# A change to a kernel

A Trainium2 kernel in Tile for eight cores. Each change is traced through the code before it is run; then its result is given, and at the end why.

## The inputs

From the reference program:

~~~python
kernel_name = 'mk_cond_seq_d2_seqx_r2_0f648b'
~~~

The reference program's inputs, by name, type and shape, before any split over the cores:

~~~text
x: bfloat16 [8, 512, 512]
fside_BxS_0: bfloat16 [8, 512]
cond_1024: bfloat16 [8, 512]
L0_cond_Wq: bfloat16 [512, 512]
L0_cond_bq: bfloat16 [512]
L0_cond_Wk: bfloat16 [512, 512]
L0_cond_bk: bfloat16 [512]
L0_cond_Wv: bfloat16 [512, 512]
L0_cond_bv: bfloat16 [512]
L0_cond_W1: bfloat16 [512, 2048]
L0_cond_b1: bfloat16 [2048]
L0_cond_W2: bfloat16 [2048, 512]
L0_cond_b2: bfloat16 [512]
L0_cond_Wc: bfloat16 [1024, 3072]
L0_cond_bc: bfloat16 [3072]
L0_cond_ln1_g: bfloat16 [512]
L0_cond_ln1_b: bfloat16 [512]
L0_cond_ln2_g: bfloat16 [512]
L0_cond_ln2_b: bfloat16 [512]
L1_cond_norm1_g: bfloat16 [512]
L1_cond_norm1_b: bfloat16 [512]
L1_cond_Wq: bfloat16 [512, 512]
L1_cond_Wk: bfloat16 [512, 512]
L1_cond_Wv: bfloat16 [512, 512]
L1_cond_Wo: bfloat16 [512, 512]
L1_cond_norm2_g: bfloat16 [512]
L1_cond_norm2_b: bfloat16 [512]
L1_cond_W1: bfloat16 [512, 2048]
L1_cond_W2: bfloat16 [2048, 512]
L1_cond_ada_W: bfloat16 [512, 3072]
L1_cond_ada_b: bfloat16 [3072]
~~~

## The kernel

This version passes the check below.

~~~python
import numpy as np
import ml_dtypes
from concourse import bass, mybir
from concourse.replica_groups import get_cc_xor_peer_info
AF = mybir.ActivationFunctionType
ALU = mybir.AluOpType
AX = mybir.AxisListType
BF = mybir.dt.bfloat16
F32 = mybir.dt.float32
I32 = mybir.dt.int32
ALL = ("core_a", "core_b", "hbm")
GROUPS = [list(range(8))]
EPS = 1e-5
def input_shard_spec():
    return {
        "x": (ALL, None, None),
        "L0_cond_Wc": (None, ALL),
        "L0_cond_bc": (ALL,),
        "L1_cond_ada_W": (None, ALL),
        "L1_cond_ada_b": (ALL,),
    }
def _constants():
    ident = np.eye(128, dtype=np.float32)
    rot = np.zeros((128, 128), np.float32)
    for h in range(4):
        for j in range(16):
            rot[32 * h + 2 * j + 1, 32 * h + j] = -1.0
            rot[32 * h + 2 * j, 32 * h + 16 + j] = 1.0
    inv = 1.0 / 10000.0 ** (np.arange(0, 32, 2, dtype=np.float32) / 32)
    fr = np.outer(np.arange(512, dtype=np.float32), inv)
    emb = np.concatenate([fr, fr], -1)
    cos = np.tile(np.cos(emb).T, (4, 1))
    sin = np.tile(np.sin(emb).T, (4, 1))
    sel = np.zeros((2, 128, 128), np.float32)
    one = np.zeros((2, 128, 32), np.float32)
    blk = np.zeros((128, 32), np.float32)
    for e in range(2):
        one[e, :, 16 * e:16 * e + 16] = 1.0
        for h in range(4):
            sel[e, 32 * h + 16 * e, 32 * h:32 * h + 32] = 1.0
    for h in range(4):
        blk[32 * h:32 * h + 32, 8 * h:8 * h + 8] = 1.0
    return np.concatenate([ident, rot, cos, sin, sel[0], sel[1], one[0], one[1], blk], 1).astype(ml_dtypes.bfloat16)
def kernel(tc, ins, outs):
    nc = tc.nc
    out = outs[0]
    V, S, G, T = nc.vector, nc.scalar, nc.gpsimd, nc.tensor
    from contextlib import ExitStack
    with ExitStack() as es:
        wp = es.enter_context(tc.sbuf_pool(name="wp", bufs=1))
        ap_ = es.enter_context(tc.sbuf_pool(name="ap", bufs=1))
        rp = es.enter_context(tc.sbuf_pool(name="rp", bufs=2))
        pp = es.enter_context(tc.psum_pool(name="pp", bufs=1))
        ps2 = es.enter_context(tc.psum_pool(name="ps2", bufs=2))
        mmn = [0]
        def mm_tile(dt=F32, shape=(128, 512), n=4):
            mmn[0] += 1
            return pp.tile(list(shape), dt, name=f"mm{mmn[0] % n}")
        cst = wp.tile([128, 1632], BF, name="cst")
        tcr = wp.tile([16, 512], BF, name="tcr")
        wc = wp.tile([128, 8, 384], BF, name="wc")
        ada = wp.tile([128, 4, 384], BF, name="ada")
        xin = wp.tile([128, 4, 512], BF, name="xin")
        b2row = wp.tile([1, 512], BF, name="b2row")
        cdr = nc.inline_tensor(_constants(), name="kconst")
        def wtile(name, kt, n, tag=None):
            return wp.tile([128, kt, n], BF, name=tag or "w_" + name)
        def wload(t, name, eng, step=None):
            kt = t.shape[1]
            src = ins[name][:, :].rearrange("(k p) n -> p k n", p=128)
            step = step or kt
            for a in range(0, kt, step):
                eng.dma_start(t[:, a:a + step, :], src[:, a:a + step, :])
            return t
        wz = ap_.tile([128, 640], BF, name="wz")
        V.memset(wz[:], 0.0)
        wzp = mm_tile()
        for i in range(9):
            T.matmul(wzp[:], wz[:, 0:128], wz[:, 128:640], start=True, stop=True)
        nc.sync.dma_start(tcr[0:8, :], ins["fside_BxS_0"][:, :])
        nc.scalar.dma_start(tcr[8:16, :], ins["cond_1024"][:, :])
        nc.sync.dma_start(cst[:, 0:128], cdr[:, 0:128])
        voff = {}
        def vload(names, nm, eng):
            rows = sum(ins[n].shape[0] // 128 for n in names)
            t = wp.tile([rows, 128], BF, name="vr" + nm)
            r = 0
            for n in names:
                k = ins[n].shape[0] // 128
                voff[n] = (nm, r)
                eng.dma_start(t[r:r + k, :], ins[n][:].rearrange("(k p) -> k p", p=128))
                r += k
            return t
        vra = vload(["L0_cond_bc", "L0_cond_ln1_g", "L0_cond_ln1_b", "L0_cond_bq", "L0_cond_bv"], "a", nc.gpsimd)
        xv = ins["x"][0, :, :].rearrange("(t p) d -> p t d", p=128)
        wcv = ins["L0_cond_Wc"][:, :].rearrange("(k p) n -> p k n", p=128)
        nc.scalar.dma_start(xin[:, 0:2, :], xv[:, 0:2, :])
        wq0 = wload(wtile("L0_cond_Wq", 4, 512), "L0_cond_Wq", nc.sync, 2)
        nc.scalar.dma_start(wc[:, 0:2, :], wcv[:, 0:2, :])
        nc.scalar.dma_start(wc[:, 2:4, :], wcv[:, 2:4, :])
        nc.sync.dma_start(wc[:, 4:6, :], wcv[:, 4:6, :])
        nc.sync.dma_start(wc[:, 6:8, :], wcv[:, 6:8, :])
        wk0 = wload(wtile("L0_cond_Wk", 4, 512), "L0_cond_Wk", nc.sync, 2)
        nc.sync.dma_start(xin[:, 2:4, :], xv[:, 2:4, :])
        wv0 = wload(wtile("L0_cond_Wv", 4, 512), "L0_cond_Wv", nc.sync, 1)
        wload(ada, "L1_cond_ada_W", nc.sync, 1)
        vrb = vload(["L1_cond_ada_b", "L0_cond_ln2_g", "L0_cond_ln2_b", "L1_cond_norm1_g", "L1_cond_norm1_b",
                     "L1_cond_norm2_g", "L1_cond_norm2_b", "L0_cond_b1"], "b", nc.sync)
        nc.sync.dma_start(b2row[:], ins["L0_cond_b2"][:].unsqueeze(0))
        w10 = wload(wtile("L0_cond_W1", 4, 2048), "L0_cond_W1", nc.sync, 1)
        nc.sync.dma_start(cst[:, 128:1632], cdr[:, 128:1632])
        w20 = wload(wtile("L0_cond_W2", 16, 512), "L0_cond_W2", nc.sync, 4)
        wq1 = wload(wtile("L1_cond_Wq", 4, 512, "w_L0_cond_Wq"), "L1_cond_Wq", nc.sync)
        wk1 = wload(wtile("L1_cond_Wk", 4, 512, "w_L0_cond_Wk"), "L1_cond_Wk", nc.sync)
        wv1 = wload(wtile("L1_cond_Wv", 4, 512, "w_L0_cond_Wv"), "L1_cond_Wv", nc.sync)
        wo1 = wload(wtile("L1_cond_Wo", 4, 512, "wc"), "L1_cond_Wo", nc.sync)
        w21 = wload(wtile("L1_cond_W2", 16, 512), "L1_cond_W2", nc.sync, 4)
        w11 = wload(wtile("L1_cond_W1", 4, 2048), "L1_cond_W1", nc.sync, 1)
        ident = cst[:, 0:128]
        rotm = cst[:, 128:256]
        cosT = cst[:, 256:768]
        sinT = cst[:, 768:1280]
        sel = [cst[:, 1280:1408], cst[:, 1408:1536]]
        onesel = [cst[:, 1536:1568], cst[:, 1568:1600]]
        blk = cst[:, 1600:1632]
        ones = ap_.tile([64, 128], BF, name="ones")
        G.memset(ones[:], 1.0)
        tcp = mm_tile(BF, (128, 4, 16))
        for i in range(4):
            T.transpose(tcp[:, i, :], tcr[:, 128 * i:128 * i + 128], ident[0:16, 0:16])
        tcT = ap_.tile([128, 4, 16], BF, name="tcT")
        V.tensor_copy(tcT[:], tcp[:])
        vcols = {}
        def vtrans(vr, nm):
            rows = vr.shape[0]
            vps = mm_tile(BF, (128, rows))
            T.transpose(vps[:], vr[:], ident[0:rows, 0:rows])
            vcols[nm] = ap_.tile([128, rows], F32, name="vcol" + nm)
            V.tensor_copy(vcols[nm][:], vps[:])
        def vc(name, k=4):
            nm, r = voff[name]
            return vcols[nm][:, r:r + k]
        def exchange(cps, bias, l):
            ccm = ap_.tile([128, 8, 3], F32, name=f"ccm{l}")
            V.tensor_tensor(ccm[:], cps[:].rearrange("p n b -> p b n"),
                            bias.unsqueeze(1).to_broadcast([128, 8, 3]), ALU.add)
            cca = ap_.tile([128, 8, 3], F32, name=f"cca{l}")
            with tc.collective(replica_groups=GROUPS, shared_outs=[cca[:]], sems=1) as cc:
                (recv,) = cc.sems
                inc = cc.remote_dma_broadcast_einops(cca[:], ccm[:], remote_sem=recv,
                                                     rearrange="R P S F -> S P R F")
                cc.wait_inc(recv, inc, acquire=[cca[:]])
            return cca
        cnds = {}
        def chunk(l, i):
            return cnds[l][:].rearrange("p s n -> p (s n)")[:, 4 * i:4 * i + 4]
        def affine(l, gi, bi, gname, bname, nm):
            ab = ap_.tile([128, 2, 4], F32, name="ab_" + nm)
            sc = ap_.tile([128, 4], F32, name="sc_" + nm)
            V.tensor_scalar(sc[:], chunk(l, gi), 1.0, None, ALU.add)
            V.scalar_tensor_tensor(ab[:, 0, :], sc[:], 0.0625, vc(gname), ALU.mult, ALU.mult)
            V.tensor_tensor(ab[:, 1, :], sc[:], vc(bname), ALU.mult)
            V.tensor_tensor(ab[:, 1, :], ab[:, 1, :], chunk(l, bi), ALU.add)
            return ab
        def ln_begin():
            return rp.tile([128, 2, 2, 6], F32, name="st", bufs=3)
        def ln_end(st, nch, xs):
            mv = rp.tile([128, 2, 2], F32, name="mv")
            for t in range(2):
                V.bn_aggr(mv[:, t, :], st[:, t, 0:nch, :].rearrange("p a b -> p (a b)"))
            vh = rp.tile([128, 2], F32, name="vh")
            y = rp.tile([128, 2], F32, name="y")
            t1 = rp.tile([128, 2], F32, name="t1")
            V.tensor_scalar(vh[:], mv[:, :, 1], EPS, None, ALU.add)
            V.tensor_scalar(y[:].bitcast(I32), vh[:].bitcast(I32), -0.5, float(0x5F3759DF), ALU.mult, ALU.add)
            for c in (3.0, 12.0):
                V.tensor_tensor(t1[:], y[:], y[:], ALU.mult)
                V.tensor_tensor(t1[:], t1[:], vh[:], ALU.mult)
                V.scalar_tensor_tensor(y[:], t1[:], c, y[:], ALU.subtract, ALU.mult)
            zs = []
            for t in range(2):
                z = rp.tile([128, 512], BF, name="z", bufs=4)
                V.tensor_scalar(z[:], xs[t], mv[:, t, 0:1], y[:, t:t + 1], ALU.subtract, ALU.mult)
                zs.append(z)
            return zs
        def to_feat(zs, ab, dst, hh, n=4):
            for u in range(2):
                tp = mm_tile(BF, (128, 2, 256), n)
                for t in range(2):
                    for i in range(2):
                        T.transpose(tp[:, i, 128 * t:128 * t + 128],
                                    zs[t][:, 128 * (2 * u + i):128 * (2 * u + i) + 128], ident)
                for i in range(2):
                    f = 2 * u + i
                    d = dst[:, f, 256 * hh:256 * hh + 256]
                    if u == 0 or n < 4:
                        V.tensor_scalar(d, tp[:, i, :], ab[:, 0, f:f + 1], ab[:, 1, f:f + 1], ALU.mult, ALU.add)
                    else:
                        S.activation(d, tp[:, i, :], AF.Identity, bias=ab[:, 1, f:f + 1], scale=ab[:, 0, f:f + 1])
        def bcast(col, nm):
            cb = rp.tile([128, 4], BF, name="cb")
            V.tensor_copy(cb[:], col)
            bp = mm_tile()
            for i in range(4):
                T.matmul(bp[:, 128 * i:128 * i + 128], cb[:, i:i + 1].to_broadcast([128, 128]), ident,
                         start=True, stop=True)
            t = ap_.tile([128, 512], BF, name=nm)
            S.copy(t[:], bp[:])
            return t
        def ln1(hh):
            st = ln_begin()
            for t in range(2):
                V.bn_stats(st[:, t, 0, :], xin[:, 2 * hh + t, :])
            return ln_end(st, 1, [xin[:, 2 * hh + t, :] for t in range(2)])
        def wtrans(w, nm):
            wt = ap_.tile([128, 4, 512], BF, name=nm)
            for j in range(4):
                tp = mm_tile(BF, (128, 4, 128))
                for i in range(4):
                    T.transpose(tp[:, i, :], w[:, i, 128 * j:128 * j + 128], ident)
                (V.tensor_copy if j % 2 == 0 else S.copy)(wt[:, j, :], tp[:].rearrange("p a b -> p (a b)"))
            return wt
        zsa = ln1(0)
        wqT = wtrans(wq0, "wqT")
        vtrans(vra, "a")
        cps = mm_tile(F32, (128, 3, 8))
        for n in range(3):
            for k in range(8):
                T.matmul(cps[:, n, :], wc[:, k, 128 * n:128 * n + 128],
                         tcT[:, k % 4, (0 if k < 4 else 8):(8 if k < 4 else 16)],
                         start=k == 0, stop=k == 7)
        cnds[0] = exchange(cps, vc("L0_cond_bc", 3), 0)
        wkT = wtrans(wk0, "wkT")
        bqc = ap_.tile([128, 4], BF, name="bqc")
        V.tensor_copy(bqc[:], vc("L0_cond_bq"))
        zsb = ln1(1)
        mw = ap_.tile([128, 4, 512], BF, name="mw")
        hT = ap_.tile([128, 4, 512], BF, name="hT")
        sc0 = 1.0 / float(np.sqrt(np.float32(512)))
        def mstep(i):
            mp = mm_tile()
            for j in range(4):
                T.matmul(mp[:], wqT[:, j, 128 * i:128 * i + 128], wkT[:, j, :], start=j == 0, stop=j == 3)
            (V.tensor_copy if i % 2 == 0 else S.copy)(mw[:, i, :], mp[:])
        mstep(0)
        ab1 = affine(0, 1, 2, "L0_cond_ln1_g", "L0_cond_ln1_b", "l0a")
        to_feat(zsa, ab1, hT, 0)
        mstep(1)
        mstep(2)
        mstep(3)
        to_feat(zsb, ab1, hT, 1)
        up = mm_tile(F32, (128, 4))
        for i in range(4):
            for j in range(4):
                T.matmul(up[:, i:i + 1], wkT[:, j, 128 * i:128 * i + 128], bqc[:, j:j + 1],
                         start=j == 0, stop=j == 3)
        uc = ap_.tile([128, 4], F32, name="uc")
        V.tensor_scalar(uc[:], up[:], sc0, None, ALU.mult)
        gT = ap_.tile([128, 4, 512], BF, name="gT")
        for i in range(4):
            gp = mm_tile()
            for j in range(4):
                T.matmul(gp[:], mw[:, j, 128 * i:128 * i + 128], hT[:, j, :], start=j == 0, stop=j == 3)
            if i % 2 == 0:
                V.tensor_scalar(gT[:, i, :], gp[:], sc0, uc[:, i:i + 1], ALU.mult, ALU.add)
            else:
                S.activation(gT[:, i, :], gp[:], AF.Identity, bias=uc[:, i:i + 1], scale=sc0)
        a1b = bcast(chunk(0, 0), "a1b")
        abv = rp.tile([128, 4], F32, name="abv")
        V.tensor_tensor(abv[:], chunk(0, 0), vc("L0_cond_bv"), ALU.mult)
        abvb = bcast(abv[:], "abvb")
        xb = [ap_.tile([128, 512], F32, name=f"xb{t}") for t in range(4)]
        for t in range(4):
            G.tensor_tensor(xb[t][:], xin[:, t, :], abvb[:], ALU.add)
        rinv = ap_.tile([128, 4], F32, name="rinv")
        v0 = ap_.tile([128, 4, 512], BF, name="v0")
        prs = []
        def l0_scores(t):
            sp = mm_tile()
            for j in range(4):
                T.matmul(sp[:], gT[:, j, 128 * t:128 * t + 128], hT[:, j, :], start=j == 0, stop=j == 3)
            nm = rp.tile([128, 1], F32, name="nm")
            V.reduce_max(nm[:], sp[:], axis=AX.X, negate=True)
            pr = rp.tile([128, 512], BF, name="pr", bufs=4)
            rs = rp.tile([128, 1], F32, name="rs")
            S.activation(pr[:], sp[:], AF.Exp, bias=nm[:], accum_out=rs[:])
            V.reciprocal(rinv[:, t:t + 1], rs[:])
            prs.append(pr)
        def l0_v(t):
            vp = ps2.tile([128, 512], F32, name="s2")
            for j in range(4):
                T.matmul(vp[:], hT[:, j, 128 * t:128 * t + 128], wv0[:, j, :], start=j == 0, stop=j == 3)
            V.tensor_tensor(v0[:, t, :], vp[:], a1b[:], ALU.mult)
        pTs = []
        def l0_pt(t):
            tp = mm_tile(BF, (128, 4, 128))
            for k in range(4):
                T.transpose(tp[:, k, :], prs[t][:, 128 * k:128 * k + 128], ident)
            pT = ap_.tile([128, 4, 128], BF, name=f"pT{t}")
            S.copy(pT[:], tp[:])
            pTs.append(pT)
        def l0_pv(hh):
            st = ln_begin()
            for t in (2 * hh, 2 * hh + 1):
                op = mm_tile()
                for k in range(4):
                    T.matmul(op[:], pTs[t][:, k, :], v0[:, k, :], start=k == 0, stop=k == 3)
                V.scalar_tensor_tensor(xb[t][:], op[:], rinv[:, t:t + 1], xb[t][:], ALU.mult, ALU.add)
                V.bn_stats(st[:, t % 2, 0, :], xb[t][:])
            return ln_end(st, 1, [xb[2 * hh + t][:] for t in range(2)])
        l0_v(0)
        l0_scores(0)
        l0_v(1)
        l0_scores(1)
        l0_v(2)
        l0_v(3)
        l0_pt(0)
        l0_pt(1)
        vtrans(vrb, "b")
        ab2 = affine(0, 4, 5, "L0_cond_ln2_g", "L0_cond_ln2_b", "l0b")
        h2T = ap_.tile([128, 4, 512], BF, name="h2T")
        zsa = l0_pv(0)
        l0_scores(2)
        l0_scores(3)
        gdum = ap_.tile([128, 1], F32, name="gdum")
        S.activation(gdum[:], prs[3][:, 0:1], AF.Gelu)
        l0_pt(2)
        l0_pt(3)
        zsb = l0_pv(1)
        a2b = bcast(chunk(0, 3), "a2b")
        to_feat(zsa, ab2, h2T, 0)
        th = ap_.tile([128, 4, 8], F32, name="th")
        S.activation(th[:], tcT[:, :, 8:16], AF.Tanh, scale=0.5)
        V.tensor_scalar(th[:], th[:], 0.5, 0.5, ALU.mult, ALU.add)
        sil = ap_.tile([128, 4, 8], BF, name="sil")
        V.tensor_tensor(sil[:], th[:], tcT[:, :, 8:16], ALU.mult)
        cps1 = mm_tile(F32, (128, 3, 8))
        for n in range(3):
            for k in range(4):
                T.matmul(cps1[:, n, :], ada[:, k, 128 * n:128 * n + 128], sil[:, k, :],
                         start=k == 0, stop=k == 3)
        cnds[1] = exchange(cps1, vc("L1_cond_ada_b", 3), 1)
        h1T = ap_.tile([128, 16, 512], BF, name="h1T")
        nb1, b1o = voff["L0_cond_b1"]
        def mlp1(w, src, hh, bias):
            for f4 in range(4):
                fp = ps2.tile([128, 4, 256], F32, name="s2")
                for q in range(4):
                    f = 4 * f4 + q
                    for j in range(4):
                        T.matmul(fp[:, q, :], w[:, j, 128 * f:128 * f + 128], src[:, j, 256 * hh:256 * hh + 256],
                                 start=j == 0, stop=j == 3)
                    if bias:
                        S.activation(h1T[:, f, 256 * hh:256 * hh + 256], fp[:, q, :], AF.Gelu,
                                     bias=vcols[nb1][:, b1o + f:b1o + f + 1])
                if not bias:
                    S.activation(h1T[:, 4 * f4:4 * f4 + 4, 256 * hh:256 * hh + 256], fp[:], AF.Gelu)
        mlp1(w10, h2T, 0, True)
        to_feat(zsb, ab2, h2T, 1)
        mlp1(w10, h2T, 1, True)
        ab3 = affine(1, 1, 0, "L1_cond_norm1_g", "L1_cond_norm1_b", "l1a")
        ab4 = affine(1, 4, 3, "L1_cond_norm2_g", "L1_cond_norm2_b", "l1b")
        gm1 = bcast(chunk(1, 2), "gm1")
        gm2 = bcast(chunk(1, 5), "gm2")
        for k in range(4):
            G.tensor_tensor(wo1[:, k, :], wo1[:, k, :], gm1[:], ALU.mult)
        for k in range(16):
            G.tensor_tensor(w21[:, k, :], w21[:, k, :], gm2[:], ALU.mult)
        xnT = ap_.tile([128, 4, 512], BF, name="wqT")
        edum = ap_.tile([128, 1], F32, name="edum")
        v1 = ap_.tile([128, 4, 512], BF, name="wkT")
        attT = ap_.tile([128, 4, 512], BF, name="mw")
        qrT = ap_.tile([128, 4, 512], BF, name="hT")
        krT = ap_.tile([128, 4, 512], BF, name="gT")
        safe = ap_.tile([128, 9], F32, name="safe")
        sc1 = float(32 ** -0.5)
        LIM = 40.0 / sc1
        A, B, ALLC = slice(0, 256), slice(256, 512), slice(0, 512)
        def l0_mlp2(hh):
            st = ln_begin()
            for t in (2 * hh, 2 * hh + 1):
                op = mm_tile()
                T.matmul(op[:], ones[0:1, :], b2row[:], start=True, stop=False)
                for f in range(16):
                    T.matmul(op[:], h1T[:, f, 128 * t:128 * t + 128], w20[:, f, :], start=False, stop=f == 15)
                gb = rp.tile([128, 512], BF, name="gb")
                for c in range(2):
                    cs = slice(256 * c, 256 * c + 256)
                    S.activation(gb[:, cs], op[:, cs], AF.Gelu)
                    V.tensor_tensor(gb[:, cs], gb[:, cs], a2b[:, cs], ALU.mult)
                    V.tensor_tensor(xb[t][:, cs], gb[:, cs], xb[t][:, cs], ALU.add)
                    V.bn_stats(st[:, t % 2, c, :], xb[t][:, cs])
            if hh == 1:
                S.activation(edum[:], gb[:, 511:512], AF.Exp, scale=0.0)
            return ln_end(st, 2, [xb[2 * hh + t][:] for t in range(2)])
        NB = [4]
        def proj(w, g, cs, eng, dst=None):
            n = cs.stop - cs.start
            qp = mm_tile(F32, (128, n), NB[0])
            for j in range(4):
                T.matmul(qp[:], w[:, j, 128 * g:128 * g + 128], xnT[:, j, cs], start=j == 0, stop=j == 3)
            qb = dst
            if qb is None:
                qb = rp.tile([128, n], BF, name="qb", bufs=5)
                o = qb[:]
            else:
                o = qb[:, cs]
            (S.copy if eng is S else V.tensor_copy)(o, qp[:])
            return qb
        def rot(qb, dst, cs, eng):
            n = cs.stop - cs.start
            rpp = mm_tile(F32, (128, n), NB[0])
            T.matmul(rpp[:], rotm, qb[:], start=True, stop=True)
            ta = rp.tile([128, n], BF, name="ta", bufs=3)
            tb = rp.tile([128, n], BF, name="tb", bufs=3)
            V.tensor_tensor(ta[:], qb[:], cosT[:, cs], ALU.mult)
            V.tensor_tensor(tb[:], rpp[:], sinT[:, cs], ALU.mult)
            eng.tensor_tensor(dst[:, cs], ta[:], tb[:], ALU.add)
        def square(qb, eng):
            sq = rp.tile([128, qb.shape[1]], BF, name="sq", bufs=3)
            if eng is S:
                S.activation(sq[:], qb[:], AF.Square)
            else:
                eng.tensor_tensor(sq[:], qb[:], qb[:], ALU.mult)
            return sq
        nqs = {}
        fls = {}
        def norms(key, sqs):
            n = max(sq.shape[1] for sq in sqs)
            m = 32 * len(sqs)
            nq = mm_tile(F32, (128, n), NB[0])
            for e, sq in enumerate(sqs):
                w = sq.shape[1]
                for c in range(0, n, w):
                    T.matmul(nq[32 * e:32 * e + 32, c:c + w], blk, sq[:], start=True, stop=True,
                             tile_position=(0, 32 * e))
            mx = rp.tile([m, 1], F32, name=f"mx{m}")
            V.reduce_max(mx[:], nq[0:m, :], axis=AX.X)
            fl = rp.tile([m, 1], BF, name=f"fl{key}", bufs=1)
            V.tensor_scalar(fl[:], mx[:], LIM, None, ALU.is_gt)
            fls[key] = fl
            nqs[key] = nq
        def guard(key, keys, col):
            nq = nqs[key]
            for i, k in enumerate(keys):
                f = fls[k]
                T.matmul(nq[:, 0:1], ones[0:f.shape[0], :], f[:], start=i == 0, stop=i == len(keys) - 1)
            V.tensor_scalar(safe[:, col:col + 1], nq[:, 0:1], 0.5, sc1, ALU.is_lt, ALU.mult)
        def vproj(t):
            vp = ps2.tile([128, 512], F32, name="s2")
            for j in range(4):
                T.matmul(vp[:], xnT[:, j, 128 * t:128 * t + 128], wv1[:, j, :], start=j == 0, stop=j == 3)
            S.copy(v1[:, t, :], vp[:])
        class St:
            pass
        H = [St(), St()]
        for h_ in H:
            h_.ps = {}
        last = St()
        def scores(hh, g, kp):
            qs = B if hh else A
            scol = 8 if (hh, g, kp) == (0, 0, 0) else 4 * hh + g
            pes = []
            for pr in range(2):
                sp = ps2.tile([128, 2, 2, 256], F32, name="s2")
                for kk in range(2):
                    k = 2 * kp + kk
                    for hl in range(2):
                        h = 2 * pr + hl
                        T.matmul(sp[:, hl, kk, :], krT[32 * h:32 * h + 32, g, 128 * k:128 * k + 128],
                                 qrT[32 * h:32 * h + 32, g, qs], start=True, stop=True)
                pe = rp.tile([128, 2, 2, 256], BF, name="pe", bufs=4)
                S.activation(pe[:], sp[:], AF.Exp, scale=safe[:, scol:scol + 1])
                pes.append(pe)
            last.pe = pes[1]
            return pes
        def pvsum(hh, g, kp, pes):
            e = g % 2
            hf = H[hh]
            if kp == 0:
                hf.pv = pp.tile([128, 256], F32, name="mm2")
                if e == 0:
                    hf.sm = pp.tile([128, 256], F32, name="mm3")
            for kk in range(2):
                k = 2 * kp + kk
                for h in range(4):
                    T.matmul(hf.pv[32 * h:32 * h + 32, :], v1[:, k, 128 * g + 32 * h:128 * g + 32 * h + 32],
                             pes[h // 2][:, h % 2, kk, :], start=k == 0, stop=k == 3, tile_position=(0, 32 * h))
                for h in range(4):
                    T.matmul(hf.sm[32 * h:32 * h + 32, :], onesel[e], pes[h // 2][:, h % 2, kk, :],
                             start=k == 0 and e == 0, stop=k == 3 and e == 1, tile_position=(0, 32 * h))
            if kp == 1:
                pvs = rp.tile([128, 256], F32, name="pvs", bufs=4)
                V.tensor_copy(pvs[:], hf.pv[:])
                hf.ps[g] = pvs
                if e == 1:
                    hf.sms = rp.tile([128, 256], F32, name="sms")
                    V.tensor_copy(hf.sms[:], hf.sm[:])
        def normalise(hh, p):
            hf = H[hh]
            qs = B if hh else A
            rib = rp.tile([128, 256], BF, name="rib")
            with nc.allow_low_precision(reason="softmax normaliser feeds a bf16 product"):
                V.reciprocal(rib[:], hf.sms[:])
            for gg in (2 * p, 2 * p + 1):
                bc = mm_tile(F32, (128, 256), 2)
                T.matmul(bc[:], sel[gg % 2], rib[:], start=True, stop=True)
                V.tensor_tensor(attT[:, gg, qs], hf.ps[gg][:], bc[:], ALU.mult)
        def wo(st, t, n):
            op = mm_tile(n=n)
            for g in range(4):
                T.matmul(op[:], attT[:, g, 128 * t:128 * t + 128], wo1[:, g, :], start=g == 0, stop=g == 3)
            for c in range(2):
                cs = slice(256 * c, 256 * c + 256)
                V.tensor_tensor(xb[t][:, cs], op[:, cs], xb[t][:, cs], ALU.add)
                V.bn_stats(st[:, t % 2, c, :], xb[t][:, cs])
        zs = l0_mlp2(0)
        to_feat(zs, ab3, xnT, 0)
        zs = l0_mlp2(1)
        def qtile(n=512):
            return rp.tile([128, n], BF, name=f"qb{n}", bufs=3)
        kb, qb = {}, {}
        qa, ka = proj(wq1, 0, A, S), proj(wk1, 0, A, S)
        sqa = [square(qa, S), square(ka, S)]
        vproj(0)
        rot(qa, qrT[:, 0, :], A, V)
        rot(ka, krT[:, 0, :], A, V)
        vproj(1)
        kb[1] = qtile()
        qb[1] = proj(wq1, 1, A, S)
        proj(wk1, 1, A, S, kb[1])
        norms("a", sqa)
        guard("a", ["a"], 8)
        to_feat(zs, ab3, xnT, 1)
        P = {}
        sqs = {}
        def SC(hh, g, kp):
            P[hh, g, kp] = scores(hh, g, kp)
        def PV(hh, g, kp):
            pvsum(hh, g, kp, P.pop((hh, g, kp)))
        def pKQ(g):
            kb[g] = proj(wk1, g, ALLC, V, qtile())
            qb[g] = proj(wq1, g, A, S)
        def sqKQ(g, eng):
            sqs[g] = [square(kb[g], eng), square(qb[g], eng)]
        def rKQ(g):
            rot(kb[g], krT[:, g, :], ALLC, G)
            rot(qb[g], qrT[:, g, :], A, G)
        def nKQ(g):
            norms(f"k{g}", sqs[g])
        def gKQ(g):
            guard(f"k{g}", [f"k{g}"], g)
        def pQB(g):
            qb[g] = proj(wq1, g, B, V)
            sqs[g] = [square(qb[g], G)]
        def rQB(g):
            rot(qb[g], qrT[:, g, :], B, G)
        def nQB(g):
            norms(f"q{g}", sqs[g])
        def gQB(g):
            guard(f"q{g}", [f"q{g}"] + ([f"k{g}"] if g else ["a", "b"]), 4 + g)
        SC(0, 0, 0)
        kb0 = proj(wk1, 0, B, V)
        sqb = [square(kb0, S)]
        proj(wk1, 1, B, S, kb[1])
        rot(kb0, krT[:, 0, :], B, V)
        norms("b", sqb)
        vproj(2)
        guard("b", ["a", "b"], 0)
        SC(0, 0, 1)
        sqKQ(1, S)
        rKQ(1)
        NB[0] = 2
        vproj(3)
        nKQ(1)
        pKQ(2)
        sqKQ(2, G)
        gKQ(1)
        pre = rp.tile([128, 16, 256], BF, name="pre", bufs=1)
        lnA = St()
        def mlp1a(f2):
            fp = mm_tile(F32, (128, 2, 256), 2)
            for q in range(2):
                f = 2 * f2 + q
                for j in range(4):
                    T.matmul(fp[:, q, :], w11[:, j, 128 * f:128 * f + 128], h2T[:, j, 0:256],
                             start=j == 0, stop=j == 3)
            V.tensor_copy(pre[:, 2 * f2:2 * f2 + 2, :], fp[:])
        def W(t):
            if t == 0:
                lnA.st = ln_begin()
            wo(lnA.st, t, 2)
            if t == 1:
                lnA.zs = ln_end(lnA.st, 2, [xb[0][:], xb[1][:]])
        PV(0, 0, 0)
        rKQ(2)
        SC(0, 1, 0)
        PV(0, 0, 1)
        nKQ(2)
        SC(0, 1, 1)
        pKQ(3)
        sqKQ(3, G)
        PV(0, 1, 0)
        gKQ(2)
        SC(0, 2, 0)
        rKQ(3)
        PV(0, 1, 1)
        nKQ(3)
        SC(0, 2, 1)
        normalise(0, 0)
        PV(0, 2, 0)
        gKQ(3)
        pQB(0)
        SC(0, 3, 0)
        PV(0, 2, 1)
        rQB(0)
        pQB(1)
        SC(0, 3, 1)
        nQB(0)
        PV(0, 3, 0)
        rQB(1)
        gQB(0)
        SC(1, 0, 0)
        nQB(1)
        PV(0, 3, 1)
        pQB(2)
        SC(1, 0, 1)
        normalise(0, 1)
        gQB(1)
        PV(1, 0, 0)
        W(0)
        SC(1, 1, 0)
        PV(1, 0, 1)
        W(1)
        rQB(2)
        SC(1, 1, 1)
        nQB(2)
        PV(1, 1, 0)
        pQB(3)
        gQB(2)
        SC(1, 2, 0)
        PV(1, 1, 1)
        rQB(3)
        to_feat(lnA.zs, ab4, h2T, 0, 2)
        nQB(3)
        SC(1, 2, 1)
        gQB(3)
        mlp1a(0)
        PV(1, 2, 0)
        SC(1, 3, 0)
        normalise(1, 0)
        mlp1a(1)
        PV(1, 2, 1)
        mlp1a(2)
        SC(1, 3, 1)
        mlp1a(3)
        PV(1, 3, 0)
        mlp1a(4)
        mlp1a(5)
        PV(1, 3, 1)
        mlp1a(6)
        mlp1a(7)
        one1 = ap_.tile([128, 1], F32, name="one1")
        S.activation(one1[:], last.pe[:, 1, 1, 255:256], AF.Identity, scale=0.0, bias=1.0)
        for f4 in range(4):
            S.activation(h1T[:, 4 * f4:4 * f4 + 4, 0:256], pre[:, 4 * f4:4 * f4 + 4, :], AF.Gelu, scale=one1[:])
        normalise(1, 1)
        st = ln_begin()
        wo(st, 2, 4)
        wo(st, 3, 4)
        zs = ln_end(st, 2, [xb[2][:], xb[3][:]])
        def route(arm, r):
            me = arm.logical - arm.logical % 8 + r
            return get_cc_xor_peer_info(me, r, node_id_4=arm.node_id_4)
        evs = [w[:].rearrange("p k n -> p (k n)").rearrange("p (t r f) -> p t r f", t=2, r=8) for w in (w10, w20)]
        def gather(cc, i, t, cs):
            every = evs[t // 2][:, t % 2, :, cs]
            for arm in tc.SwitchCoreId([mybir.EngineType.Pool], n=128):
                r = arm.logical % 8
                if r == 0:
                    total = sum(bin(route(arm, q).peer_dma_mask).count("1") for q in range(1, 8))
                    if i == 0:
                        cc.wait_entry_barrier(synchronizes=evs)
                    cc.wait_inc(cc.sems[i], total, acquire=[every])
                else:
                    to = route(arm, r)
                    cc.remote_dma(every[:, r, :], every[:, 0, :], remote_sem=cc.sems[i], pid=to.peer_pid,
                                  routing_id=to.peer_routing_id, dma_engine_mask=to.peer_dma_mask)
            nc.sync.dma_start(out[:, 128 * t:128 * t + 128, cs].rearrange("r p f -> p r f"), every)
        def mlp2(cc, t, cs, i):
            n = cs.stop - cs.start
            op = mm_tile(F32, (128, n))
            for f in range(16):
                T.matmul(op[:], h1T[:, f, 128 * t:128 * t + 128], w21[:, f, cs], start=f == 0, stop=f == 15)
            V.tensor_tensor(evs[t // 2][:, t % 2, 0, cs], op[:], xb[t][:, cs], ALU.add)
            gather(cc, i, t, cs)
        with tc.collective(replica_groups=GROUPS, shared_outs=evs, sems=5) as cc:
            mlp2(cc, 0, ALLC, 0)
            mlp2(cc, 1, ALLC, 1)
            to_feat(zs, ab4, h2T, 1)
            mlp1(w11, h2T, 1, False)
            mlp2(cc, 2, ALLC, 2)
            mlp2(cc, 3, A, 3)
            mlp2(cc, 3, B, 4)
~~~

## The check

Each version is built for the chip and then run in the instruction-level simulator with its race detector on. The run must end, and the outputs must be finite and agree with the reference within bounds. A version can fail by a data race, a semaphore race, a deadlock, NaN or inf, wrong values, a read of memory that it has not written, or a refusal by the build. The simulator fills memory that was never written with NaN and refuses most reads of bytes that still belong to an earlier tile. Tile gives a tile its slot at its first write; tiles of one tag take their slots in the order in which the code first writes them, while other ready work may be reordered; a deadlock over slots is found when the kernel is built.

## Change 1, to the kernel above

~~~diff
--- before.py
+++ after.py
@@ -53,6 +53,8 @@
         pp = es.enter_context(tc.psum_pool(name="pp", bufs=1))
         ps2 = es.enter_context(tc.psum_pool(name="ps2", bufs=2))
         mmn = [0]
+        EN = mybir.EngineType
+        es.enter_context(tc.manual_schedule(engines={EN.PE, EN.Activation}))
         def mm_tile(dt=F32, shape=(128, 512), n=4):
             mmn[0] += 1
             return pp.tile(list(shape), dt, name=f"mm{mmn[0] % n}")
@@ -74,9 +76,11 @@
             return t
         wz = ap_.tile([128, 640], BF, name="wz")
         V.memset(wz[:], 0.0)
-        wzp = mm_tile()
-        for i in range(9):
-            T.matmul(wzp[:], wz[:, 0:128], wz[:, 128:640], start=True, stop=True)
+        def warm(n):
+            wzp = ps2.tile([128, 512], F32, name="s2")
+            for i in range(n):
+                T.matmul(wzp[:], wz[:, 0:128], wz[:, 128:640], start=True, stop=True)
+        warm(8)
         nc.sync.dma_start(tcr[0:8, :], ins["fside_BxS_0"][:, :])
         nc.scalar.dma_start(tcr[8:16, :], ins["cond_1024"][:, :])
         nc.sync.dma_start(cst[:, 0:128], cdr[:, 0:128])
@@ -125,11 +129,6 @@
         blk = cst[:, 1600:1632]
         ones = ap_.tile([64, 128], BF, name="ones")
         G.memset(ones[:], 1.0)
-        tcp = mm_tile(BF, (128, 4, 16))
-        for i in range(4):
-            T.transpose(tcp[:, i, :], tcr[:, 128 * i:128 * i + 128], ident[0:16, 0:16])
-        tcT = ap_.tile([128, 4, 16], BF, name="tcT")
-        V.tensor_copy(tcT[:], tcp[:])
         vcols = {}
         def vtrans(vr, nm):
             rows = vr.shape[0]
@@ -220,7 +219,15 @@
                     T.transpose(tp[:, i, :], w[:, i, 128 * j:128 * j + 128], ident)
                 (V.tensor_copy if j % 2 == 0 else S.copy)(wt[:, j, :], tp[:].rearrange("p a b -> p (a b)"))
             return wt
+        man = ExitStack()
+        man.enter_context(tc.manual_schedule(engines={EN.DVE}))
         zsa = ln1(0)
+        tcp = mm_tile(BF, (128, 4, 16))
+        for i in range(4):
+            T.transpose(tcp[:, i, :], tcr[:, 128 * i:128 * i + 128], ident[0:16, 0:16])
+        tcT = ap_.tile([128, 4, 16], BF, name="tcT")
+        V.tensor_copy(tcT[:], tcp[:])
+        warm(4)
         wqT = wtrans(wq0, "wqT")
         vtrans(vra, "a")
         cps = mm_tile(F32, (128, 3, 8))
@@ -230,25 +237,29 @@
                          tcT[:, k % 4, (0 if k < 4 else 8):(8 if k < 4 else 16)],
                          start=k == 0, stop=k == 7)
         cnds[0] = exchange(cps, vc("L0_cond_bc", 3), 0)
-        wkT = wtrans(wk0, "wkT")
         bqc = ap_.tile([128, 4], BF, name="bqc")
         V.tensor_copy(bqc[:], vc("L0_cond_bq"))
-        zsb = ln1(1)
+        warm(2)
+        wkT = wtrans(wk0, "wkT")
         mw = ap_.tile([128, 4, 512], BF, name="mw")
         hT = ap_.tile([128, 4, 512], BF, name="hT")
         sc0 = 1.0 / float(np.sqrt(np.float32(512)))
         def mstep(i):
-            mp = mm_tile()
+            mp = ps2.tile([128, 512], F32, name="s2")
             for j in range(4):
                 T.matmul(mp[:], wqT[:, j, 128 * i:128 * i + 128], wkT[:, j, :], start=j == 0, stop=j == 3)
-            (V.tensor_copy if i % 2 == 0 else S.copy)(mw[:, i, :], mp[:])
+            S.copy(mw[:, i, :], mp[:])
         mstep(0)
+        stb = ln_begin()
+        for t in range(2):
+            V.bn_stats(stb[:, t, 0, :], xin[:, 2 + t, :])
         ab1 = affine(0, 1, 2, "L0_cond_ln1_g", "L0_cond_ln1_b", "l0a")
+        mstep(1)
         to_feat(zsa, ab1, hT, 0)
-        mstep(1)
+        zsb = ln_end(stb, 1, [xin[:, 2 + t, :] for t in range(2)])
         mstep(2)
+        a1b = bcast(chunk(0, 0), "a1b")
         mstep(3)
-        to_feat(zsb, ab1, hT, 1)
         up = mm_tile(F32, (128, 4))
         for i in range(4):
             for j in range(4):
@@ -256,6 +267,16 @@
                          start=j == 0, stop=j == 3)
         uc = ap_.tile([128, 4], F32, name="uc")
         V.tensor_scalar(uc[:], up[:], sc0, None, ALU.mult)
+        v0 = ap_.tile([128, 4, 512], BF, name="v0")
+        def l0_v(t):
+            vp = ps2.tile([128, 512], F32, name="s2")
+            for j in range(4):
+                T.matmul(vp[:], hT[:, j, 128 * t:128 * t + 128], wv0[:, j, :], start=j == 0, stop=j == 3)
+            V.tensor_tensor(v0[:, t, :], vp[:], a1b[:], ALU.mult)
+        l0_v(0)
+        to_feat(zsb, ab1, hT, 1)
+        man.close()
+        l0_v(1)
         gT = ap_.tile([128, 4, 512], BF, name="gT")
         for i in range(4):
             gp = mm_tile()
@@ -265,7 +286,6 @@
                 V.tensor_scalar(gT[:, i, :], gp[:], sc0, uc[:, i:i + 1], ALU.mult, ALU.add)
             else:
                 S.activation(gT[:, i, :], gp[:], AF.Identity, bias=uc[:, i:i + 1], scale=sc0)
-        a1b = bcast(chunk(0, 0), "a1b")
         abv = rp.tile([128, 4], F32, name="abv")
         V.tensor_tensor(abv[:], chunk(0, 0), vc("L0_cond_bv"), ALU.mult)
         abvb = bcast(abv[:], "abvb")
@@ -273,7 +293,6 @@
         for t in range(4):
             G.tensor_tensor(xb[t][:], xin[:, t, :], abvb[:], ALU.add)
         rinv = ap_.tile([128, 4], F32, name="rinv")
-        v0 = ap_.tile([128, 4, 512], BF, name="v0")
         prs = []
         def l0_scores(t):
             sp = mm_tile()
@@ -286,11 +305,11 @@
             S.activation(pr[:], sp[:], AF.Exp, bias=nm[:], accum_out=rs[:])
             V.reciprocal(rinv[:, t:t + 1], rs[:])
             prs.append(pr)
-        def l0_v(t):
-            vp = ps2.tile([128, 512], F32, name="s2")
-            for j in range(4):
-                T.matmul(vp[:], hT[:, j, 128 * t:128 * t + 128], wv0[:, j, :], start=j == 0, stop=j == 3)
-            V.tensor_tensor(v0[:, t, :], vp[:], a1b[:], ALU.mult)
+        th = ap_.tile([128, 4, 8], F32, name="th")
+        S.activation(th[:], tcT[:, :, 8:16], AF.Tanh, scale=0.5)
+        V.tensor_scalar(th[:], th[:], 0.5, 0.5, ALU.mult, ALU.add)
+        sil = ap_.tile([128, 4, 8], BF, name="sil")
+        V.tensor_tensor(sil[:], th[:], tcT[:, :, 8:16], ALU.mult)
         pTs = []
         def l0_pt(t):
             tp = mm_tile(BF, (128, 4, 128))
@@ -308,9 +327,7 @@
                 V.scalar_tensor_tensor(xb[t][:], op[:], rinv[:, t:t + 1], xb[t][:], ALU.mult, ALU.add)
                 V.bn_stats(st[:, t % 2, 0, :], xb[t][:])
             return ln_end(st, 1, [xb[2 * hh + t][:] for t in range(2)])
-        l0_v(0)
         l0_scores(0)
-        l0_v(1)
         l0_scores(1)
         l0_v(2)
         l0_v(3)
@@ -329,11 +346,6 @@
         zsb = l0_pv(1)
         a2b = bcast(chunk(0, 3), "a2b")
         to_feat(zsa, ab2, h2T, 0)
-        th = ap_.tile([128, 4, 8], F32, name="th")
-        S.activation(th[:], tcT[:, :, 8:16], AF.Tanh, scale=0.5)
-        V.tensor_scalar(th[:], th[:], 0.5, 0.5, ALU.mult, ALU.add)
-        sil = ap_.tile([128, 4, 8], BF, name="sil")
-        V.tensor_tensor(sil[:], th[:], tcT[:, :, 8:16], ALU.mult)
         cps1 = mm_tile(F32, (128, 3, 8))
         for n in range(3):
             for k in range(4):
@@ -376,23 +388,24 @@
         sc1 = float(32 ** -0.5)
         LIM = 40.0 / sc1
         A, B, ALLC = slice(0, 256), slice(256, 512), slice(0, 512)
-        def l0_mlp2(hh):
-            st = ln_begin()
-            for t in (2 * hh, 2 * hh + 1):
-                op = mm_tile()
-                T.matmul(op[:], ones[0:1, :], b2row[:], start=True, stop=False)
-                for f in range(16):
-                    T.matmul(op[:], h1T[:, f, 128 * t:128 * t + 128], w20[:, f, :], start=False, stop=f == 15)
-                gb = rp.tile([128, 512], BF, name="gb")
-                for c in range(2):
-                    cs = slice(256 * c, 256 * c + 256)
-                    S.activation(gb[:, cs], op[:, cs], AF.Gelu)
-                    V.tensor_tensor(gb[:, cs], gb[:, cs], a2b[:, cs], ALU.mult)
-                    V.tensor_tensor(xb[t][:, cs], gb[:, cs], xb[t][:, cs], ALU.add)
-                    V.bn_stats(st[:, t % 2, c, :], xb[t][:, cs])
-            if hh == 1:
+        lst = [ln_begin(), ln_begin()]
+        def l0_mlp2(t):
+            st = lst[t // 2]
+            op = mm_tile()
+            T.matmul(op[:], ones[0:1, :], b2row[:], start=True, stop=False)
+            for f in range(16):
+                T.matmul(op[:], h1T[:, f, 128 * t:128 * t + 128], w20[:, f, :], start=False, stop=f == 15)
+            gb = rp.tile([128, 512], BF, name="gb")
+            for c in range(2):
+                cs = slice(256 * c, 256 * c + 256)
+                S.activation(gb[:, cs], op[:, cs], AF.Gelu)
+                V.tensor_tensor(gb[:, cs], gb[:, cs], a2b[:, cs], ALU.mult)
+                V.tensor_tensor(xb[t][:, cs], gb[:, cs], xb[t][:, cs], ALU.add)
+                V.bn_stats(st[:, t % 2, c, :], xb[t][:, cs])
+            if t == 3:
                 S.activation(edum[:], gb[:, 511:512], AF.Exp, scale=0.0)
-            return ln_end(st, 2, [xb[2 * hh + t][:] for t in range(2)])
+        def l0_ln(hh):
+            return ln_end(lst[hh], 2, [xb[2 * hh + t][:] for t in range(2)])
         NB = [4]
         def proj(w, g, cs, eng, dst=None):
             n = cs.stop - cs.start
@@ -514,9 +527,13 @@
                 cs = slice(256 * c, 256 * c + 256)
                 V.tensor_tensor(xb[t][:, cs], op[:, cs], xb[t][:, cs], ALU.add)
                 V.bn_stats(st[:, t % 2, c, :], xb[t][:, cs])
-        zs = l0_mlp2(0)
+        l0_mlp2(0)
+        l0_mlp2(1)
+        zs = l0_ln(0)
+        l0_mlp2(2)
         to_feat(zs, ab3, xnT, 0)
-        zs = l0_mlp2(1)
+        l0_mlp2(3)
+        zs = l0_ln(1)
         def qtile(n=512):
             return rp.tile([128, n], BF, name=f"qb{n}", bufs=3)
         kb, qb = {}, {}
~~~

### Trace

1. The hunks in order.
 - A kernel-wide `tc.manual_schedule(engines={EN.PE, EN.Activation})` enters `es`.
 - The warm-up matmuls move from an `mm` tile to `warm(n)` on the ps2 tag `s2`.
 - `tcp`/`tcT` move after `ln1(0)`, followed by `warm(4)`. `EN.DVE` is made manual from `ln1(0)` to `man.close()`.
 - `wkT` moves after `bqc` and `warm(2)`. `mstep` uses `s2` and only `S.copy`.
 - The second LN is split into `stb` and `ln_end`; `a1b`, `v0`, `l0_v(0)` and `l0_v(1)` move earlier.
 - `th`/`sil` move before `l0_pt`.
 - `l0_mlp2` becomes per tile `t`, with `lst` and `l0_ln`.

2. PSUM space. `pp` has tags mm0 to mm3, one buffer each, at most 2 KiB: `(128, 512)` F32 is 2048 bytes and `(128, 4, 128)` BF is 1024, so 4 banks. Tag `s2` is sized by its largest tile, `[128, 4, 256]` F32 = 4096 bytes, with 2 buffers: 4 banks. The total is 8, which the Trainium skill gives as the whole PSUM. The warm and `mstep` tiles are 2048 bytes and add nothing.

3. Who writes the moved names before they are read? `wz` is set by `V.memset` before `warm(8)`. `tcT` is copied before `cps` and before `sil`. `vcols["a"]` comes from `vtrans(vra, "a")` before `exchange`. `a1b` is made by `bcast(chunk(0, 0), "a1b")` after `cnds[0]` and before `l0_v(0)`. `l0_v(0)` reads `hT[:, j, 0:128]`, written by `to_feat(zsa, ab1, hT, 0)`; `l0_v(1)` reads 128:256, the same half. `l0_v(2)` and `l0_v(3)` come after the second `to_feat`. Every read has its writer.

4. Early manual order, one trip. PE: `mstep(0)` writes one `s2` slot, and ACT copies it. `mstep(1)` does likewise, then the `to_feat` transposes wait for `zsa` only; the DVE and ACT evacuations wait for `ab1`, which waits for the exchange issued earlier. `ln_end(stb, ...)` follows on DVE. `mstep(2)` needs the slot of `mstep(0)`, released by an earlier ACT copy. The `a1b` broadcast needs `cb` from DVE, after `ln_end`; nothing there waits on later PE work. No cycle in this stretch.

5. The `st` tag has 3 buffers. Writers in order: `ln1(0)`, `stb`, `l0_pv(0)`, `l0_pv(1)`, `lst[0]`, `lst[1]`. `lst[0]` is tile 5 and reuses the second slot, `stb`'s, long read. `lst[1]` reuses that of `l0_pv(0)`, read by its own `ln_end`. The `z` tag has 4 buffers: `l0_ln(0)` takes tiles 9 and 10 after the earlier `to_feat(zsa, ab2, ...)`; `l0_ln(1)` takes 11 and 12 after `to_feat(zsb, ab2, ...)`. Both close.

6. `l0_mlp2(t)`: t = 0 and 1 fill `lst[0][:, 0]` and `[:, 1]`; t = 2 and 3 fill `lst[1]`. `l0_ln(0)` follows t = 1, and `l0_ln(1)` follows t = 3. `gb` has 2 buffers, each freed by its own tile's DVE work. The Exp preload moves to `t == 3`, the same tile as before. Values are unchanged.

7. Now the code the diff does not edit, but which PE must run in written order under the new context. Which mm tiles are held across another allocation of their tag? `norms` takes `nq = mm_tile(F32, (128, n), NB[0])` and stores it in `nqs`; `guard` later writes it again with `T.matmul(nq[:, 0:1], ones[0:f.shape[0], :], f[:], ...)` and DVE reads it. The tile is not free until then.
 - "a": `norms("a", sqa)` then `guard("a", ...)` directly. Fine.
 - "b": `norms("b", sqb)`, `vproj(2)` (tag `s2`), then `guard("b", ...)`. Fine.

8. "k1": after `NB[0] = 2` the lines run `vproj(3)`, `nKQ(1)`, `pKQ(2)`, `sqKQ(2, G)`, `gKQ(1)`. Let `mmn` become c in `nKQ(1)`: nq is `mm{c % 2}`. `pKQ(2)` makes two projections: `proj(wk1, 2, ALLC, V, qtile())` takes c + 1, the other tag; `proj(wq1, 2, A, S)` takes c + 2, whose `% 2` equals that of c. This is nq's tag, with `bufs=1`. The conclusion holds for either parity of c, so the shifted counter does not matter.

9. So the first matmul of the wq1 projection needs the slot of the nq of "k1". That slot is released after `gKQ(1)`, whose accesses include a PE matmul written after `pKQ(2)`. Can PE run the guard first? In the unchanged kernel it can: the guard matmul writes a tile that already has its slot and needs only `fl`, so it is ready work that may be reordered ahead of the blocked projection. With PE named in `tc.manual_schedule`, the written order is kept, so the projection stands before the guard: projection waits for release, release waits for guard, guard waits behind projection. This is a cycle.

10. Does any changed line separate them? The last hunk ends at `kb, qb = {}, {}`; the sequence of `nKQ`, `pKQ` and `gKQ` has no hunk. `man.close()` ends only the DVE context, while the PE one belongs to `es`, which lives to the end of `kernel`.

11. The pattern recurs: `nKQ(2)`, `SC(0, 1, 1)`, `pKQ(3)`, `PV(0, 1, 0)`, `gKQ(2)` again puts two `n=2` tiles between. `nKQ(3)` has `normalise(0, 0)` before `gKQ(3)`, with two `bc` tiles at c + 1 and c + 2: blocked too. `nQB(0)` has only the one tile of `rQB(1)` before `gQB(0)`, so it closes.

12. Weighing. Space, `st`, `z` and the moved reads close. The slot cycle at `nKQ(1)`/`pKQ(2)`/`gKQ(1)` is certain if manual scheduling keeps PE in written order, as its name says; the lines defining that call are not printed, and this is the remaining doubt. The forecast is a deadlock over the `mm` slot, found when the kernel is built.

Verdict before the run: it deadlocks (chance of passing: 8 in 100).

### Result

The version deadlocked.

~~~text
concourse.bass_interp.DeadlockException: Deadlock detected!
Tile mm1_1291 (needed by I-1292, InstMatmult from kernel.py::414) is waiting for a slot of tag 'mm1' (without tag= or offset=, a tile's tag is its name) of pool 'pp' (bufs=1); all of that tag's slots are held by mm1_1276.
If the tiles on a line above must be live at the same time, raise bufs= for their tag or give some of them another tag.
Core 0, ins I-1293, InstMatmult from kernel.py::414 deadlocked waiting for instruction I-1292, InstMatmult from kernel.py::414 to start in instruction I-1293
Core 0, ins I-1294, InstMatmult from kernel.py::414 deadlocked waiting for instruction I-1293, InstMatmult from kernel.py::414 to start in instruction I-1294
Core 0, ins I-1297, InstTensorCopy from kernel.py::421 deadlocked waiting for instruction I-1295, InstMatmult from kernel.py::414 to complete in instruction I-1297
Core 0, ins I-1301, InstTensorTensor from kernel.py::437 deadlocked waiting for instruction I-1297, InstTensorCopy from kernel.py::421 to complete in instruction I-1301
Core 0, ins I-1302, InstMatmult from kernel.py::460 deadlocked waiting for instruction I-1295, InstMatmult from kernel.py::414 to start in instruction I-1302
Core 0, ins I-1303, InstTensorScalarPtr from kernel.py::461 deadlocked waiting for instruction I-1302, InstMatmult from kernel.py::460 to complete in instruction I-1303
Core 0, ins I-1307, InstMatmult from kernel.py::500 deadlocked waiting for instruction I-1302, InstMatmult from kernel.py::460 to start in instruction I-1307
Core 0, ins I-1308, InstMatmult from kernel.py::500 deadlocked waiting for instruction I-1307, InstMatmult from kernel.py::500 to start in instruction I-1308
Core 0, ins I-1309, InstMatmult from kernel.py::500 deadlocked waiting for instruction I-1307, InstM
~~~

## Trying a fix

Steps 8 and 9 found this. `mm1_1276` is the "k1" `nq`; I-1292, at line 414, opens the wq1 projection that wants `mm1`, and I-1302, at line 460, is the guard matmul queued behind I-1295. The message is cut after I-1308. The guard needs its own short-lived tile.

~~~diff
--- before.py
+++ after.py
@@ -437,5 +437,4 @@
                 eng.tensor_tensor(sq[:], qb[:], qb[:], ALU.mult)
             return sq
-        nqs = {}
         fls = {}
         def norms(key, sqs):
@@ -453,7 +452,6 @@
             V.tensor_scalar(fl[:], mx[:], LIM, None, ALU.is_gt)
             fls[key] = fl
-            nqs[key] = nq
         def guard(key, keys, col):
-            nq = nqs[key]
+            nq = mm_tile(F32, (128, 1), NB[0])
             for i, k in enumerate(keys):
                 f = fls[k]
~~~

The `norms` tile is now released after `reduce_max`, and the guard tile is written and read at once, which also covers "k2", "k3" and "q1". Each slot is then awaited only from earlier written accesses. PSUM stays at 8 banks, since the new tile uses the same tags. The shifted `mmn` changes parities only. The `pe`, `sq`, `qb` and `pvs` counts close. The remaining risk is manual order inside the last collective, which the deadlock hid. Chance of passing: 86 in 100.

The patched version passed the check.

The run confirms the forecast; it was not a run on a chip. The patch cures the fault and keeps the manual order. Each guard now waits for the previous tile of its tag. Two sentences are too wide: "Each slot is then awaited only from earlier written accesses" fails for `wq1`, whose load is written before `wtrans(wq0, "wqT")` reads that slot; "parities only" omits `n=4`, where tags shift modulo 4.

## Why change 1 failed

The deciding rule comes from the message and the code: when an engine issues in written order, a tag with `bufs=1` cannot give its slot to a new tile ahead of a later-written use of the old one. Before the change PE was not manual, so the guard matmul, which already had its slot, could go ahead of the blocked projection.

On a chip. The build stops while the instructions are being ordered, so no program exists and nothing reaches a chip.

The trace in hindsight. The forecast of a deadlock was right, and steps 8 and 9 decided it.

Step 11 is correct but incomplete: `nQB(1)` also has `pQB(2)` and the two `bc` tiles of `normalise(0, 1)` before `gQB(1)`, three tiles with `n=2`, so it would block too. The patched version gives every guard its own tile, which covers these repeats; none was run as a failure of its own.

Step 9 took from its name that `manual_schedule` keeps PE in written order. The waits of I-1302 on I-1295 and of I-1307 on I-1302, between matmuls into different tiles, settle that doubt. Steps 2 to 6 named no second fault, and the pass of the patched version shows none. Three of their details are inexact, with no effect on the result. In step 4 the `to_feat` transposes wait for `mm` slots too, which the earlier evacuations of `wtrans(wk0, "wkT")` release. The list of `st` writers in step 5 omits `lnA.st` and the last `st`. In step 6 the `gb` of `t == 3` is also read by the Exp preload on ACT, so DVE work alone does not free it.

To carry over. When a change fixes an engine's issue order, look for each tile that this engine reads or writes again after other work, and count the allocations of its tag in between against `bufs`. With `bufs=1`, one allocation of that same tag whose first write the same engine issues before that later use is a cycle.
